# A change to a kernel

A Trainium2 kernel in Tile for eight cores. Each change is traced through the code before it is run; then its result is given, and at the end why.

## The inputs

The reference program's inputs, by name, type and shape, before any split over the cores:

~~~text
x: bfloat16 [32, 512, 64]
adj: bfloat16 [512, 512]
L0_gnn_weight_self: bfloat16 [64, 64]
L0_gnn_weight_neighbor: bfloat16 [64, 64]
L0_gnn_bias: bfloat16 [64]
L1_gnn_net_params: bfloat16 [8192]
L2_gnn_W: bfloat16 [64, 64]
L2_gnn_a: bfloat16 [128]
L3_gnn_Wh: bfloat16 [8, 64, 128]
L3_gnn_bh: bfloat16 [8, 128]
L3_gnn_W_out: bfloat16 [1024, 64]
L3_gnn_b_out: bfloat16 [64]
~~~

## The kernel

This version passes the check below.

~~~python
from concourse import mybir, bass
from concourse.masks import make_identity
F32 = mybir.dt.float32
BF = mybir.dt.bfloat16
F16 = mybir.dt.float16
AF = mybir.ActivationFunctionType
ALU = mybir.AluOpType
AX = mybir.AxisListType
P = 128
T = 4
N = 512
F = 64
H = 8
D = 128
NB = 4
BIG2 = -9000000000000000.0
BIG3 = -1e16
def input_shard_spec():
    return {"x": (("core_a", "core_b", "hbm"), None, None)}
def kernel(tc, ins, outs):
    nc = tc.nc
    V, S, G, PE = nc.vector, nc.scalar, nc.gpsimd, nc.tensor
    out = outs[0]
    with (
        tc.sbuf_pool(name="const", bufs=1) as cp,
        tc.sbuf_pool(name="state", bufs=1) as sp,
        tc.sbuf_pool(name="work", bufs=2) as wp,
        tc.sbuf_pool(name="small", bufs=4) as mp,
        tc.psum_pool(name="ps_s", bufs=5) as ps_s,
        tc.psum_pool(name="ps_a", bufs=2) as ps_a,
        tc.psum_pool(name="ps_o", bufs=1) as ps_o,
    ):
        S.preload_act_table_set("natural_log_exp_and_others")
        adjn = wp.tile([P, T, N], BF, name="pts", bufs=3)
        nc.sync.dma_start(out=adjn[:], in_=ins["adj"][:, :].rearrange("(p t) m -> p t m", t=T))
        xin = cp.tile([P, NB, T, F], BF, name="xin")
        nc.gpsimd.dma_start(out=xin[:], in_=ins["x"][:, :, :].rearrange("b (p t) f -> p b t f", t=T))
        bWs = cp.tile([P, 2, F], BF, name="bWs")
        bWn = cp.tile([P, 2, F], BF, name="bWn")
        bW1 = cp.tile([P, 2, 2, F], BF, name="bW1")
        V.memset(bWs[:], 0.0)
        V.memset(bWn[:], 0.0)
        V.memset(bW1[:], 0.0)
        npv = ins["L1_gnn_net_params"][:].rearrange("(l f g) -> f l g", l=2, f=F)
        WhP = cp.tile([P, H // 2, D], BF, name="WhP")
        WhZ = cp.tile([P, H // 2, 2, D], BF, name="WhZ")
        G.memset(WhZ[:], 0.0)
        wv = ins["L3_gnn_Wh"][:, :, :].rearrange("(i two) c d -> two c i d", two=2)
        b0 = cp.tile([1, 2, F], BF, name="b0")
        b0v = ins["L0_gnn_bias"][:].rearrange("(o f) -> o f", o=1)
        for h in range(2):
            sl = slice(h * F, (h + 1) * F)
            nc.sync.dma_start(out=bWs[sl, h, :], in_=ins["L0_gnn_weight_self"][:, :])
            nc.sync.dma_start(out=bWn[sl, h, :], in_=ins["L0_gnn_weight_neighbor"][:, :])
            nc.sync.dma_start(out=b0[:, h, :], in_=b0v)
        for h in range(2):
            nc.sync.dma_start(out=bW1[h * F:(h + 1) * F, :, h, :], in_=npv)
        W2 = cp.tile([F, F], BF, name="W2")
        nc.sync.dma_start(out=W2[:], in_=ins["L2_gnn_W"][:, :])
        a2 = cp.tile([F, 2], BF, name="a2")
        with nc.allow_non_contiguous_dma("small"):
            nc.sync.dma_start(out=a2[:], in_=ins["L2_gnn_a"][:].rearrange("(k f) -> f k", k=2))
        for h in range(2):
            nc.sync.dma_start(out=WhP[h * F:(h + 1) * F, :, :], in_=wv[h])
            nc.sync.dma_start(out=WhZ[h * F:(h + 1) * F, :, h, :], in_=wv[h])
        bhn = cp.tile([H, D], BF, name="bhn")
        nc.sync.dma_start(out=bhn[:], in_=ins["L3_gnn_bh"][:, :])
        Wout = cp.tile([P, H, F], BF, name="Wout")
        nc.sync.dma_start(out=Wout[:], in_=ins["L3_gnn_W_out"][:, :].rearrange("(h d) f -> d h f", h=H))
        bout = cp.tile([P, F], BF, name="bout")
        nc.sync.dma_start(out=bout[:], in_=ins["L3_gnn_b_out"][:].rearrange("(o f) -> o f", o=1).to_broadcast([P, F]))
        idf = cp.tile([P, P], F32, name="idf")
        make_identity(nc, idf[:])
        idb = cp.tile([P, P], BF, name="idb")
        V.tensor_copy(idb[:], idf[:])
        idh = cp.tile([P, P], F16, name="idh")
        V.tensor_copy(idh[:], idf[:])
        ones = cp.tile([1, P], BF, name="ones")
        V.memset(ones[:], 1.0)
        eps = cp.tile([P, 1], F32, name="eps")
        V.memset(eps[:], 1e-5)
        adjv = adjn[:].rearrange("p t (q j) -> p t j q", j=T)
        adjT = cp.tile([P, T, N], BF, name="adjT")
        for j in range(T):
            pt = ps_s.tile([P, 2 * N], BF, name="pq")
            for t in range(T):
                PE.transpose(pt[:, t * P:(t + 1) * P], adjv[:, t, j, :], idb[:])
            if j % 2:
                V.tensor_copy(adjT[:, j, :], pt[:, 0:N])
            else:
                S.copy(adjT[:, j, :], pt[:, 0:N])
        adjp = cp.tile([P, T, N], BF, name="adjp")
        mask3 = wp.tile([P, T, N], F16, name="p", bufs=3)
        mask3b = cp.tile([P, T, N], BF, name="mask3b")
        adjm = cp.tile([P, T, N], BF, name="adjm")
        mb2 = cp.tile([P, T, N], BF, name="mb2")
        nid = cp.tile([P, P], BF, name="nid")
        W2T = cp.tile([P, 2, F], BF, name="W2T")
        wa1 = cp.tile([P, 2], F16, name="wa1")
        wa2 = cp.tile([P, 2, P], F16, name="wa2")
        bhT = cp.tile([P, H], F32, name="bhT")
        crow = cp.tile([1, F], BF, name="crow")
        M = cp.tile([P, H // 2, F], BF, name="M")
        A = cp.tile([P, H // 2, P], BF, name="A")
        G.memset(A[:], 0.0)
        rhs = [[cp.tile([P, 8, N], F16, name="rhs%d%d" % (k, e)) for e in range(2)] for k in range(2)]
        Z = [[cp.tile([P, N], BF, name="z%d%d" % (k, e)) for e in range(2)] for k in range(2)]
        def setup_l2():
            for t in range(T):
                V.tensor_copy(adjp[:, t, :].rearrange("p (j q) -> p j q", j=T), adjv[:, t])
            V.tensor_scalar(mb2[:], adjp[:], 0.0, BIG2, ALU.is_le, ALU.mult)
            G.memset(W2T[:], 0.0)
            G.memset(wa1[:], 0.0)
            W2d = wp.tile([F, 2, F], BF, name="W2d", bufs=1)
            G.tensor_copy(W2d[:], W2[:].unsqueeze(1).to_broadcast([F, 2, F]))
            pt = ps_s.tile([P, 2 * N], BF, name="pq")
            PE.transpose(pt[:, 0:F], W2d[:].rearrange("o k f -> o (k f)"), idb[0:F, 0:F])
            S.copy(W2T[0:F, 0, :], pt[0:F, 0:F])
            S.copy(W2T[F:P, 1, :], pt[F:P, 0:F])
            pa = ps_s.tile([P, N], F32, name="pq")
            PE.matmul(pa[:, 0:2], W2d[:].rearrange("o k f -> o (k f)"), a2[:], start=True, stop=True)
            S.copy(wa1[0:F, 0:1], pa[0:F, 0:1])
            S.copy(wa1[F:P, 1:2], pa[F:P, 0:1])
            wa2c = mp.tile([P, 1], F32, name="wa2c", bufs=1)
            S.copy(wa2c[:], pa[:, 1:2])
            G.memset(wa2[:], 0.0)
            for b in range(2):
                sl = slice(b * F, (b + 1) * F)
                G.tensor_copy(wa2[sl, b, :], wa2c[sl].to_broadcast([F, P]))
        def setup_l3():
            V.tensor_scalar(mask3[:], adjp[:], 0.0, None, ALU.is_equal)
            V.tensor_scalar(nid[:], idf[:], BIG3, None, ALU.mult)
            for k in range(2):
                for e in range(2):
                    dst = slice(F, P) if e == 0 else slice(0, F)
                    rv = rhs[k][e][dst, :, :].rearrange("p (t o) n -> p t o n", o=2)
                    for o in range(2):
                        nc.sync.dma_start(out=rv[:, :, o, :], in_=mask3[o * F:(o + 1) * F, :, :])
                    lo = F if e == 0 else 0
                    V.tensor_copy(Z[k][e][dst, :].rearrange("p (k n) -> p k n", n=F),
                                  nid[dst, lo:lo + F].unsqueeze(1).to_broadcast([F, 8, F]))
            V.tensor_scalar(mask3b[:], adjp[:], 0.0, None, ALU.is_equal)
            V.tensor_tensor(adjm[:], adjp[:], mask3b[:], ALU.add)
            pt = ps_s.tile([P, 2 * N], BF, name="pq")
            PE.transpose(pt[:, 0:H], bhn[:], idb[0:H, 0:H])
            bhb = mp.tile([P, H], BF, name="bhb", bufs=1)
            V.tensor_copy(bhb[:], pt[:, 0:H])
            V.tensor_scalar(bhT[:], pt[:, 0:H], 0.99, None, ALU.mult)
            pa = ps_s.tile([P, N], F32, name="pq")
            for h in range(H):
                PE.matmul(pa[0:1, 0:F], bhb[:, h:h + 1], Wout[:, h, :], start=(h == 0), stop=(h == H - 1))
            V.tensor_scalar(crow[:], pa[0:1, 0:F], 0.01, None, ALU.mult)
            pt = ps_s.tile([P, 2 * N], BF, name="pq")
            for i in range(H // 2):
                PE.transpose(pt[:, i * P:(i + 1) * P], WhP[:, i, :], idb[:])
            wt = wp.tile([P, N], BF, name="wt", bufs=1)
            V.tensor_copy(wt[:], pt[:, 0:N])
            pa = ps_s.tile([P, N], F32, name="pq")
            pm = ps_s.tile([P, N], F32, name="pq")
            for h in range(H):
                w = wt[:, h * F:(h + 1) * F]
                PE.matmul(pa[0:F, h * F:(h + 1) * F], w, w, start=True, stop=True)
                PE.matmul(pm[(h % 2) * F:(h % 2 + 1) * F, (h // 2) * F:(h // 2 + 1) * F], w, Wout[:, h, :], start=True, stop=True)
            V.tensor_copy(A[0:F].rearrange("c i d -> c (i d)"), pa[0:F, :])
            V.tensor_scalar(M[:].rearrange("p i f -> p (i f)"), pm[:, 0:H // 2 * F], 0.01, None, ALU.mult)
        def layernorm(xv, hv, nb):
            g = nb * T
            st = mp.tile([P, g, 6], F32, name="ln_s")
            mv = mp.tile([P, nb, T, 2], F32, name="ln_m")
            for b in range(nb):
                for t in range(T):
                    V.bn_stats(st[:, b * T + t, :], xv[:, b, t, :])
            for b in range(nb):
                for t in range(T):
                    V.bn_aggr(mv[:, b, t, :], st[:, b * T + t, :])
            lv = mp.tile([P, g], F32, name="ln_l")
            S.activation(lv[:].rearrange("p (b t) -> p b t", t=T), mv[:, :, :, 1], AF.Ln, bias=eps[:])
            r = mp.tile([P, g], F32, name="ln_r")
            S.activation(r[:], lv[:], AF.Exp, scale=-0.5)
            c = wp.tile([P, g, F], F32, name="ln_c")
            V.tensor_tensor(c[:].rearrange("p (b t) f -> p b t f", t=T), xv,
                            mv[:, :, :, 0:1].to_broadcast([P, nb, T, F]), ALU.subtract)
            for b in range(nb):
                V.scalar_tensor_tensor(hv[:, b], c[:, b * T:(b + 1) * T, :], 0.0,
                                       r[:, b * T:(b + 1) * T].unsqueeze(2).to_broadcast([P, T, F]), ALU.max, ALU.mult)
        def transpose_pair(src, dst, idn, dt):
            pt = ps_a.tile([P, 2 * N], dt, name="pa")
            for t in range(T):
                PE.transpose(pt[:, t * P:(t + 1) * P], src[:, t, :], idn[:])
            V.tensor_copy(dst[:], pt[:, 0:N])
        def normalise(po, dst):
            r = mp.tile([P, T], F32, name="rec")
            V.reciprocal(r[:], po[:, :, F])
            V.tensor_tensor(dst, po[:, :, 0:F], r[:].unsqueeze(2).to_broadcast([P, T, F]), ALU.mult)
        def adj_mul(h):
            pa = ps_a.tile([P, N], F32, name="pa")
            for j in range(T):
                PE.matmul(pa[:], h[:, j, :], adjT[:, j, :], start=(j == 0), stop=(j == T - 1))
            return pa
        def prologue(k):
            xv = xin[:, 2 * k:2 * k + 2]
            yield
            h = wp.tile([P, T, 2, F], F16, name="h")
            layernorm(xv, h[:].rearrange("p t b f -> p b t f"), 2)
            h2d = h[:].rearrange("p t b f -> p t (b f)")
            hT = wp.tile([P, N], F16, name="hT")
            transpose_pair(h2d, hT, idh, F16)
            pa = adj_mul(h2d)
            ts = wp.tile([P, N], F16, name="ts")
            S.copy(ts[:], pa[:])
            po = ps_s.tile([P, T, 2, F], F32, name="pq")
            for t in range(T):
                o = po[:, t].rearrange("p b f -> p (b f)")
                PE.matmul(o, hT[:, t * P:(t + 1) * P], bWs[:].rearrange("p b f -> p (b f)"), start=True, stop=False)
                PE.matmul(o, ts[:, t * P:(t + 1) * P], bWn[:].rearrange("p b f -> p (b f)"), start=False, stop=False)
                PE.matmul(o, ones[:], b0[:].rearrange("p b f -> p (b f)"), start=False, stop=True)
            x1 = sp.tile([P, 2, T, F], F32, name="x1_%d" % k)
            V.tensor_tensor(x1[:], xv, po[:].rearrange("p t b f -> p b t f"), ALU.add)
            yield
            h = wp.tile([P, T, 2, F], F16, name="h")
            layernorm(x1[:], h[:].rearrange("p t b f -> p b t f"), 2)
            pa = adj_mul(h[:].rearrange("p t b f -> p t (b f)"))
            ts = wp.tile([P, N], F16, name="ts")
            S.copy(ts[:], pa[:])
            po = ps_s.tile([P, T, 2, F], F32, name="pq")
            for t in range(T):
                PE.matmul(po[:, t].rearrange("p b f -> p (b f)"), ts[:, t * P:(t + 1) * P],
                          bW1[:, 0].rearrange("p b f -> p (b f)"), start=True, stop=True)
            yield
            z = wp.tile([P, T, P], BF, name="z")
            S.activation(z[:], po[:].rearrange("p t b f -> p t (b f)"), AF.Relu)
            pa = adj_mul(z)
            tz = wp.tile([P, N], BF, name="tz")
            S.copy(tz[:], pa[:])
            po = ps_s.tile([P, T, 2, F], F32, name="pq")
            for t in range(T):
                PE.matmul(po[:, t].rearrange("p b f -> p (b f)"), tz[:, t * P:(t + 1) * P],
                          bW1[:, 1].rearrange("p b f -> p (b f)"), start=True, stop=True)
            x2 = sp.tile([P, 2, T, F], F32, name="x2_%d" % k)
            for b in range(2):
                V.scalar_tensor_tensor(x2[:, b], po[:, :, b, :], 0.0, x1[:, b], ALU.max, ALU.add)
            yield
            h = wp.tile([P, T, 2, F], F16, name="h")
            layernorm(x2[:], h[:].rearrange("p t b f -> p b t f"), 2)
            hT = wp.tile([P, N], F16, name="hT")
            transpose_pair(h[:].rearrange("p t b f -> p t (b f)"), hT, idh, F16)
            po = ps_s.tile([P, T, 2, F], F32, name="pq")
            for t in range(T):
                PE.matmul(po[:, t].rearrange("p b f -> p (b f)"), hT[:, t * P:(t + 1) * P],
                          W2T[:].rearrange("p b f -> p (b f)"), start=True, stop=True)
            wh = wp.tile([P, 2, T, F + 1], F16, name="wh")
            G.memset(wh[:, :, :, F:F + 1], 1.0)
            S.copy(wh[:, :, :, 0:F].rearrange("p b t f -> p t b f"), po[:])
            pe1 = ps_s.tile([P, T, 2], F32, name="pq")
            for t in range(T):
                PE.matmul(pe1[:, t, :], hT[:, t * P:(t + 1) * P], wa1[:], start=True, stop=True)
            e1 = mp.tile([P, 2, T], F32, name="e1")
            V.tensor_copy(e1[:].rearrange("p b t -> p t b"), pe1[:])
            x3 = sp.tile([P, 2, T, F], F32, name="x3_%d" % k)
            st[k] = (x2, hT, wh, e1, x3)
            yield
        tasks = {}
        def add(slot, fn, prio=3):
            tasks.setdefault(slot, []).append((prio, fn))
        taken = set()
        def add_back(u, g, rv, done):
            while taken & {g, g + 1, g + 2}:
                g += 1
            taken.update((g, g + 1, g + 2))
            def av(ts):
                if 0 in ts:
                    u.po = ps_o.tile([P, T, F + 1], F32, name="po")
                for t in ts:
                    for j in range(T):
                        PE.matmul(u.po[:, t, :], u.pts[:, t * T + j, :], rv()[:, j, :], start=(j == 0), stop=(j == T - 1))
            add(g, lambda: av((0, 1)))
            add(g + 1, lambda: av((2,)))
            add(g + 2, lambda: (av((3,)), done()))
            return g
        def add_transpose(u, g, dma):
            if dma:
                def go():
                    u.pts = wp.tile([P, T * T, P], F16, name="pts", bufs=3)
                    nc.sync.dma_start_transpose(out=u.pts[:], in_=u.p[:].rearrange("p t m -> p (t m)"))
                add(g, go, 2)
                return g + 6
            def half(v):
                if v == 0:
                    u.pts = wp.tile([P, T * T, P], F16, name="pts", bufs=3)
                pt = ps_s.tile([P, 2 * N], F16, name="pq")
                for c in range(8):
                    t, j = 2 * v + c // T, c % T
                    PE.transpose(pt[:, c * P:(c + 1) * P], u.p[:, t, j * P:(j + 1) * P], idh[:])
                dv = u.pts[:, 8 * v:8 * v + 8, :].rearrange("p c n -> p (c n)")
                if v:
                    S.copy(dv, pt[:])
                else:
                    V.tensor_copy(dv, pt[:])
            add(g, lambda: half(0))
            add(g + 2, lambda: half(1))
            return g + 3
        class Obj:
            pass
        def soft(u, t):
            if t == 0:
                u.p = wp.tile([P, T, N], F16, name="p", bufs=3)
            pq = u.pq[t]
            mx = mp.tile([P, 1], F32, name="mx", bufs=8)
            V.tensor_tensor_reduce(pq[:], pq[:], adjm[:, t, :], 1.0, -3.0e38, ALU.mult, ALU.max, mx[:])
            nm = mp.tile([P, 1], F32, name="nm", bufs=8)
            G.tensor_scalar(nm[:], mx[:], -1.0, None, ALU.mult)
            S.activation(u.p[:, t, :], pq[:], AF.Exp, bias=nm[:])
        LEAD = 2
        def l2_unit(b, g, dma):
            u = Obj()
            x2, hT, wh, e1, x3 = st[b // 2]
            e1 = e1[:, b % 2]
            x2, x3, wh = x2[:, b % 2], x3[:, b % 2], wh[:, b % 2]
            def pre():
                u.pb = ps_a.tile([P, N], F32, name="pa")
                PE.matmul(u.pb[:], wa2[:, b % 2, :], hT[:], start=True, stop=True)
                u.lg = [wp.tile([P, N], F32, name="lg", bufs=7) for t in range(T)]
                u.mx = mp.tile([P, T], F32, name="mx2")
            def mid():
                m1 = mp.tile([P, T], F32, name="m1")
                V.tensor_tensor(m1[:], u.mx[:], e1, ALU.add)
                m2 = mp.tile([P, T], F32, name="m2")
                V.scalar_tensor_tensor(m2[:], m1[:], 0.2, m1[:], ALU.mult, ALU.max)
                u.c1 = mp.tile([P, T], F32, name="c1")
                V.tensor_tensor(u.c1[:], e1, m2[:], ALU.subtract)
                u.c2 = mp.tile([P, T], F32, name="c2")
                V.scalar_tensor_tensor(u.c2[:], e1, 0.2, m2[:], ALU.mult, ALU.subtract)
                u.p = wp.tile([P, T, N], F16, name="p", bufs=3)
            def ex(t):
                p2 = wp.tile([P, N], F16, name="p2")
                S.activation(u.p[:, t, :], u.lg[t][:], AF.Exp, bias=u.c1[:, t:t + 1])
                S.activation(p2[:], u.lg[t][:], AF.Exp, bias=u.c2[:, t:t + 1], scale=0.2)
                V.tensor_tensor(u.p[:, t, :], u.p[:, t, :], p2[:], ALU.max)
            def done():
                hp = wp.tile([P, T, F], F32, name="hp")
                normalise(u.po, hp[:])
                mn = wp.tile([P, T, F], F32, name="mn")
                V.tensor_scalar(mn[:], hp[:], 0.0, None, ALU.min)
                S.activation(mn[:], mn[:], AF.Exp)
                V.scalar_tensor_tensor(x3, hp[:], 0.0, x2, ALU.max, ALU.add)
                V.scalar_tensor_tensor(x3, mn[:], -1.0, x3, ALU.add, ALU.add)
            add(g - LEAD, pre, 0)
            for t in range(T):
                add(g + t, lambda t=t: V.tensor_tensor_reduce(u.lg[t][:], u.pb[:], mb2[:, t, :], 1.0, -3.0e38, ALU.add, ALU.max, u.mx[:, t:t + 1]), 1)
                add(g + T + t, lambda t=t: ex(t), 1)
            add(g + T - 1, mid, 2)
            add_back(u, add_transpose(u, g + 2 * T - 1, dma), lambda: wh, done)
        Bs = {}
        def l3_start(bi, g):
            B = Bs[bi] = Obj()
            B.x3 = st[bi // 2][4][:, bi % 2]
            B.R = rhs[bi % 2]
            def s0():
                B.h = wp.tile([P, T, F + 1], F16, name="h3", bufs=3)
                G.memset(B.h[:, :, F:F + 1], 1.0)
                layernorm(B.x3.unsqueeze(1), B.h[:, :, 0:F].unsqueeze(1), 1)
                B.hh = wp.tile([P, T, 2, F], F16, name="hh")
                G.tensor_copy(B.hh[:], B.h[:, :, 0:F].unsqueeze(2).to_broadcast([P, T, 2, F]))
            def s1():
                B.hT = wp.tile([P, N], F16, name="hT3")
                transpose_pair(B.hh[:].rearrange("p t b f -> p t (b f)"), B.hT, idh, F16)
                for e in range(2):
                    sl = slice(e * F, (e + 1) * F)
                    nc.sync.dma_start(out=B.R[e][sl, :, :], in_=B.hT[sl, :].unsqueeze(1).to_broadcast([F, 8, N]))
                B.cat = wp.tile([P, H, N], BF, name="cat")
                B.oT = [wp.tile([P, N], F16, name="oT", bufs=8) for i in range(H // 2)]
                B.on = {}
            add(g, s0)
            add(g + 3, s1)
        def l3_q(bi, i, g):
            B = Bs[bi]
            def go():
                zz = Z[i % 2]
                pa = ps_a.tile([P, N], F32, name="pa")
                PE.matmul(pa[:], A[:, i, :], B.hT[:], start=True, stop=True)
                zs = wp.tile([P, N], BF, name="zs")
                S.copy(zs[:], pa[:])
                G.tensor_copy(zz[0][0:F, :], zs[0:F, :])
                G.tensor_copy(zz[1][F:P, :], zs[F:P, :])
            add(g, go)
        def head_unit(bi, hd, g, dma):
            B = Bs[bi]
            u = Obj()
            u.pq = {}
            i, e = hd // 2, hd % 2
            def scores(t):
                zz = Z[i % 2][e]
                pq = u.pq[t] = ps_s.tile([P, N], F32, name="pq")
                for o in range(2):
                    blk = 2 * t + o
                    PE.matmul(pq[o * F:(o + 1) * F, :], zz[:, blk * F:(blk + 1) * F], B.R[e][:, blk, :], start=True, stop=True)
            def done():
                if e == 0:
                    B.on[i] = wp.tile([P, T, 2, F], F16, name="on")
                normalise(u.po, B.on[i][:, :, e, :])
            def ot():
                transpose_pair(B.on[i][:].rearrange("p t b f -> p t (b f)"), B.oT[i], idh, F16)
            def wh(k):
                pa = ps_a.tile([P, N], F32, name="pa")
                PE.matmul(pa[:], WhZ[:, i, k, :], B.oT[i][:], start=True, stop=True)
                S.activation(B.cat[:, 2 * i + k, :], pa[:], AF.Relu, bias=bhT[:, 2 * i + k:2 * i + k + 1], scale=0.99)
            if e == 0:
                l3_q(bi, i, g - 7)
            for t in range(T):
                add(g + t - t % 2 - LEAD, lambda t=t: scores(t), 0)
                add(g + t, lambda t=t: soft(u, t), 1)
            gb = add_transpose(u, g + T - 1, dma)
            gb = add_back(u, gb, lambda: B.h, done)
            if e == 1:
                add(gb + 4, ot)
                add(gb + 6, lambda: wh(0))
                add(gb + 7, lambda: wh(1))
            return gb + 8
        def out_pre(bi, g):
            B = Bs[bi]
            def h2(t):
                if t == 0:
                    B.ph = ps_a.tile([P, T, F], F32, name="pa")
                tl = slice(t * P, (t + 1) * P)
                PE.matmul(B.ph[:, t, :], ones[:], crow[:], start=True, stop=False)
                for i in range(H // 2):
                    PE.matmul(B.ph[:, t, :], B.oT[i][:, tl], M[:, i, :], start=False, stop=False)
                for hd in range(H):
                    PE.matmul(B.ph[:, t, :], B.cat[:, hd, tl], Wout[:, hd, :], start=False, stop=(hd == H - 1))
            def split():
                hl = B.hl = wp.tile([P, T, 3, F], BF, name="hl")
                B.hv = wp.tile([P, T, F + 1], BF, name="hv")
                G.memset(B.hv[:, :, F:F + 1], 1.0)
                V.tensor_copy(hl[:, :, 0, :], B.ph[:])
                V.tensor_tensor(hl[:, :, 1, :], B.ph[:], hl[:, :, 0, :], ALU.subtract)
                G.tensor_copy(hl[:, :, 2, :], hl[:, :, 0, :])
                G.tensor_copy(B.hv[:, :, 0:F], hl[:, :, 0, :])
            def tr(k):
                x = wp.tile([P, N], BF, name="t%d" % k)
                transpose_pair(B.hl[:, :, k:k + 2, :].rearrange("p t b f -> p t (b f)"), x, idb, BF)
                if k == 0:
                    B.t1 = x
                else:
                    B.t2 = x
            for t in range(T):
                add(g + t, lambda t=t: h2(t))
            add(g + T, split)
            add(g + T + 1, lambda: tr(0))
            add(g + T + 2, lambda: tr(1))
            return g + T + 3
        def out_unit(bi, g, dma, ob):
            B = Bs[bi]
            u = Obj()
            u.pq = {}
            def scores(t):
                pq = u.pq[t] = ps_s.tile([P, N], F32, name="pq")
                tl = slice(t * P, (t + 1) * P)
                PE.matmul(pq[:], nid[:], mask3b[:, t, :], start=True, stop=False)
                PE.matmul(pq[:], B.t1[0:F, tl], B.t1[0:F, :], start=False, stop=False)
                PE.matmul(pq[:], B.t1[:, tl], B.t2[:], start=False, stop=True)
            def done():
                y = wp.tile([P, T, F], F32, name="y")
                normalise(u.po, y[:])
                V.tensor_tensor(y[:], y[:], bout[:].unsqueeze(1).to_broadcast([P, T, F]), ALU.add)
                yl = wp.tile([P, T, F], F32, name="yl")
                V.scalar_tensor_tensor(yl[:], y[:], 0.01, y[:], ALU.mult, ALU.max)
                V.tensor_tensor(ob.rearrange("p (t f) -> p t f", t=T), yl[:], B.x3, ALU.add)
            for t in range(T):
                add(g + t - t % 2 - LEAD, lambda t=t: scores(t), 0)
                add(g + t, lambda t=t: soft(u, t), 1)
            gb = add_transpose(u, g + T - 1, dma)
            gb = add_back(u, gb, lambda: B.hv, done)
            return gb + 3
        st = {}
        pros = [prologue(0), prologue(1)]
        for stage in range(5):
            for pr in pros:
                next(pr)
            if stage == 1:
                setup_l2()
            if stage == 2:
                setup_l3()
        obs = [sp.tile([P, NB - 1, T * F], BF, name="ob0"), sp.tile([P, 1, T * F], BF, name="ob1")]
        evs = [sp.tile([P, 8, NB - 1, T * F], BF, name="ev0"), sp.tile([P, 8, 1, T * F], BF, name="ev1")]
        ov = out[:, :, :].rearrange("(r b) (p t) f -> p r b (t f)", b=NB, t=T)
        g = LEAD
        for b in range(NB):
            l2_unit(b, g, True)
            g += T
        l3_start(0, LEAD + 17)
        g = LEAD + 17 + 12
        ready = {}
        for b in range(NB):
            dma = b < NB - 1
            for hd in range(H):
                if b > 0 and hd == 6:
                    assert ready[b - 1] <= g - LEAD, (ready, g)
                    out_unit(b - 1, g, True, obs[0][:, b - 1, :])
                    g += T
                if hd == 3 and b < NB - 1:
                    l3_start(b + 1, g)
                last = head_unit(b, hd, g, dma)
                g += T
            ready[b] = out_pre(b, last)
        g = ready[NB - 1] + LEAD
        out_unit(NB - 1, g, False, obs[1][:, 0, :])
        ET = mybir.EngineType
        with tc.manual_schedule(engines={ET.PE, ET.DVE, ET.Activation, ET.Pool}):
            for slot in sorted(tasks):
                for _, fn in sorted(tasks[slot], key=lambda z: z[0]):
                    fn()
        for k, (b0_, nb) in enumerate(((0, NB - 1), (NB - 1, 1))):
            ev = evs[k]
            with tc.collective(replica_groups=[list(range(8))], shared_outs=[ev[:]], sems=1) as cc:
                (recv,) = cc.sems
                cc.remote_dma_broadcast_einops(ev[:].rearrange("p r b f -> p r (b f)"), obs[k][:].rearrange("p b f -> p (b f)"),
                                               remote_sem=recv, repeat="R p f -> S p R f")
                cc.wait_inc(recv, 16, acquire=[ev[:]])
            for b in range(nb):
                nc.sync.dma_start(out=ov[:, :, b0_ + b, :], in_=ev[:, :, b, :])
~~~

## The check

Each version is built for the chip and then run in the instruction-level simulator with its race detector on. The run must end, and the outputs must be finite and agree with the reference within bounds. A version can fail by a data race, a semaphore race, a deadlock, NaN or inf, wrong values, a read of memory that it has not written, or a refusal by the build. The simulator fills memory that was never written with NaN and refuses most reads of bytes that still belong to an earlier tile. Tile gives a tile its slot at its first write; tiles of one tag take their slots in the order in which the code first writes them, while other ready work may be reordered; a deadlock over slots is found when the kernel is built.

## Change 1, to the kernel above

~~~diff
--- before.py
+++ after.py
@@ -31,7 +31,7 @@
         tc.psum_pool(name="ps_o", bufs=1) as ps_o,
     ):
         S.preload_act_table_set("natural_log_exp_and_others")
-        adjn = wp.tile([P, T, N], BF, name="pts", bufs=3)
+        adjn = wp.tile([P, T, N], BF, name="pts", bufs=4)
         nc.sync.dma_start(out=adjn[:], in_=ins["adj"][:, :].rearrange("(p t) m -> p t m", t=T))
         xin = cp.tile([P, NB, T, F], BF, name="xin")
         nc.gpsimd.dma_start(out=xin[:], in_=ins["x"][:, :, :].rearrange("b (p t) f -> p b t f", t=T))
@@ -90,7 +90,7 @@
             else:
                 S.copy(adjT[:, j, :], pt[:, 0:N])
         adjp = cp.tile([P, T, N], BF, name="adjp")
-        mask3 = wp.tile([P, T, N], F16, name="p", bufs=3)
+        mask3 = wp.tile([P, T, N], F16, name="p", bufs=4)
         mask3b = cp.tile([P, T, N], BF, name="mask3b")
         adjm = cp.tile([P, T, N], BF, name="adjm")
         mb2 = cp.tile([P, T, N], BF, name="mb2")
@@ -164,6 +164,9 @@
             V.tensor_copy(A[0:F].rearrange("c i d -> c (i d)"), pa[0:F, :])
             V.tensor_scalar(M[:].rearrange("p i f -> p (i f)"), pm[:, 0:H // 2 * F], 0.01, None, ALU.mult)
         def layernorm(xv, hv, nb):
+            for _ in ln_steps(xv, hv, nb):
+                pass
+        def ln_steps(xv, hv, nb):
             g = nb * T
             st = mp.tile([P, g, 6], F32, name="ln_s")
             mv = mp.tile([P, nb, T, 2], F32, name="ln_m")
@@ -173,6 +176,7 @@
             for b in range(nb):
                 for t in range(T):
                     V.bn_aggr(mv[:, b, t, :], st[:, b * T + t, :])
+            yield
             lv = mp.tile([P, g], F32, name="ln_l")
             S.activation(lv[:].rearrange("p (b t) -> p b t", t=T), mv[:, :, :, 1], AF.Ln, bias=eps[:])
             r = mp.tile([P, g], F32, name="ln_r")
@@ -180,9 +184,11 @@
             c = wp.tile([P, g, F], F32, name="ln_c")
             V.tensor_tensor(c[:].rearrange("p (b t) f -> p b t f", t=T), xv,
                             mv[:, :, :, 0:1].to_broadcast([P, nb, T, F]), ALU.subtract)
+            yield
             for b in range(nb):
                 V.scalar_tensor_tensor(hv[:, b], c[:, b * T:(b + 1) * T, :], 0.0,
                                        r[:, b * T:(b + 1) * T].unsqueeze(2).to_broadcast([P, T, F]), ALU.max, ALU.mult)
+            yield
         def transpose_pair(src, dst, idn, dt):
             pt = ps_a.tile([P, 2 * N], dt, name="pa")
             for t in range(T):
@@ -280,13 +286,13 @@
         def add_transpose(u, g, dma):
             if dma:
                 def go():
-                    u.pts = wp.tile([P, T * T, P], F16, name="pts", bufs=3)
+                    u.pts = wp.tile([P, T * T, P], F16, name="pts", bufs=4)
                     nc.sync.dma_start_transpose(out=u.pts[:], in_=u.p[:].rearrange("p t m -> p (t m)"))
                 add(g, go, 2)
-                return g + 6
+                return g + 7
             def half(v):
                 if v == 0:
-                    u.pts = wp.tile([P, T * T, P], F16, name="pts", bufs=3)
+                    u.pts = wp.tile([P, T * T, P], F16, name="pts", bufs=4)
                 pt = ps_s.tile([P, 2 * N], F16, name="pq")
                 for c in range(8):
                     t, j = 2 * v + c // T, c % T
@@ -303,7 +309,7 @@
             pass
         def soft(u, t):
             if t == 0:
-                u.p = wp.tile([P, T, N], F16, name="p", bufs=3)
+                u.p = wp.tile([P, T, N], F16, name="p", bufs=4)
             pq = u.pq[t]
             mx = mp.tile([P, 1], F32, name="mx", bufs=8)
             V.tensor_tensor_reduce(pq[:], pq[:], adjm[:, t, :], 1.0, -3.0e38, ALU.mult, ALU.max, mx[:])
@@ -330,26 +336,31 @@
                 V.tensor_tensor(u.c1[:], e1, m2[:], ALU.subtract)
                 u.c2 = mp.tile([P, T], F32, name="c2")
                 V.scalar_tensor_tensor(u.c2[:], e1, 0.2, m2[:], ALU.mult, ALU.subtract)
-                u.p = wp.tile([P, T, N], F16, name="p", bufs=3)
+                u.p = wp.tile([P, T, N], F16, name="p", bufs=4)
             def ex(t):
                 p2 = wp.tile([P, N], F16, name="p2")
                 S.activation(u.p[:, t, :], u.lg[t][:], AF.Exp, bias=u.c1[:, t:t + 1])
                 S.activation(p2[:], u.lg[t][:], AF.Exp, bias=u.c2[:, t:t + 1], scale=0.2)
                 V.tensor_tensor(u.p[:, t, :], u.p[:, t, :], p2[:], ALU.max)
             def done():
-                hp = wp.tile([P, T, F], F32, name="hp")
-                normalise(u.po, hp[:])
-                mn = wp.tile([P, T, F], F32, name="mn")
-                V.tensor_scalar(mn[:], hp[:], 0.0, None, ALU.min)
-                S.activation(mn[:], mn[:], AF.Exp)
-                V.scalar_tensor_tensor(x3, hp[:], 0.0, x2, ALU.max, ALU.add)
-                V.scalar_tensor_tensor(x3, mn[:], -1.0, x3, ALU.add, ALU.add)
+                u.hp = wp.tile([P, T, F], F32, name="hp")
+                normalise(u.po, u.hp[:])
+                u.mn = wp.tile([P, T, F], F32, name="mn")
+                V.tensor_scalar(u.mn[:], u.hp[:], 0.0, None, ALU.min)
+            def done2():
+                S.activation(u.mn[:], u.mn[:], AF.Exp)
+                V.scalar_tensor_tensor(x3, u.hp[:], 0.0, x2, ALU.max, ALU.add)
+            def done3():
+                V.scalar_tensor_tensor(x3, u.mn[:], -1.0, x3, ALU.add, ALU.add)
             add(g - LEAD, pre, 0)
             for t in range(T):
                 add(g + t, lambda t=t: V.tensor_tensor_reduce(u.lg[t][:], u.pb[:], mb2[:, t, :], 1.0, -3.0e38, ALU.add, ALU.max, u.mx[:, t:t + 1]), 1)
                 add(g + T + t, lambda t=t: ex(t), 1)
             add(g + T - 1, mid, 2)
-            add_back(u, add_transpose(u, g + 2 * T - 1, dma), lambda: wh, done)
+            gb = add_back(u, add_transpose(u, g + 2 * T - 1, dma), lambda: wh, done)
+            add(gb + 3, done2)
+            add(gb + 5, done3)
+            return gb + 6
         Bs = {}
         def l3_start(bi, g):
             B = Bs[bi] = Obj()
@@ -358,7 +369,12 @@
             def s0():
                 B.h = wp.tile([P, T, F + 1], F16, name="h3", bufs=3)
                 G.memset(B.h[:, :, F:F + 1], 1.0)
-                layernorm(B.x3.unsqueeze(1), B.h[:, :, 0:F].unsqueeze(1), 1)
+                B.ln = ln_steps(B.x3.unsqueeze(1), B.h[:, :, 0:F].unsqueeze(1), 1)
+                next(B.ln)
+            def s0b():
+                next(B.ln)
+            def s0c():
+                next(B.ln)
                 B.hh = wp.tile([P, T, 2, F], F16, name="hh")
                 G.tensor_copy(B.hh[:], B.h[:, :, 0:F].unsqueeze(2).to_broadcast([P, T, 2, F]))
             def s1():
@@ -371,18 +387,22 @@
                 B.oT = [wp.tile([P, N], F16, name="oT", bufs=8) for i in range(H // 2)]
                 B.on = {}
             add(g, s0)
-            add(g + 3, s1)
+            add(g + 1, s0b)
+            add(g + 3, s0c)
+            add(g + 5, s1)
         def l3_q(bi, i, g):
             B = Bs[bi]
             def go():
-                zz = Z[i % 2]
                 pa = ps_a.tile([P, N], F32, name="pa")
                 PE.matmul(pa[:], A[:, i, :], B.hT[:], start=True, stop=True)
-                zs = wp.tile([P, N], BF, name="zs")
-                S.copy(zs[:], pa[:])
-                G.tensor_copy(zz[0][0:F, :], zs[0:F, :])
-                G.tensor_copy(zz[1][F:P, :], zs[F:P, :])
+                B.zs = wp.tile([P, N], BF, name="zs")
+                S.copy(B.zs[:], pa[:])
+            def put(e, c):
+                sl, cl = slice(e * F, (e + 1) * F), slice(c * N // 2, (c + 1) * N // 2)
+                G.tensor_copy(Z[i % 2][e][sl, cl], B.zs[sl, cl])
             add(g, go)
+            for k in range(4):
+                add(g + 2 + k, lambda k=k: put(k // 2, k % 2), 2)
         def head_unit(bi, hd, g, dma):
             B = Bs[bi]
             u = Obj()
@@ -405,7 +425,7 @@
                 PE.matmul(pa[:], WhZ[:, i, k, :], B.oT[i][:], start=True, stop=True)
                 S.activation(B.cat[:, 2 * i + k, :], pa[:], AF.Relu, bias=bhT[:, 2 * i + k:2 * i + k + 1], scale=0.99)
             if e == 0:
-                l3_q(bi, i, g - 7)
+                l3_q(bi, i, g - 9)
             for t in range(T):
                 add(g + t - t % 2 - LEAD, lambda t=t: scores(t), 0)
                 add(g + t, lambda t=t: soft(u, t), 1)
@@ -428,26 +448,27 @@
                 for hd in range(H):
                     PE.matmul(B.ph[:, t, :], B.cat[:, hd, tl], Wout[:, hd, :], start=False, stop=(hd == H - 1))
             def split():
-                hl = B.hl = wp.tile([P, T, 3, F], BF, name="hl")
+                hl = B.hl = wp.tile([P, T, 2, 2, F], BF, name="hl")
                 B.hv = wp.tile([P, T, F + 1], BF, name="hv")
                 G.memset(B.hv[:, :, F:F + 1], 1.0)
-                V.tensor_copy(hl[:, :, 0, :], B.ph[:])
-                V.tensor_tensor(hl[:, :, 1, :], B.ph[:], hl[:, :, 0, :], ALU.subtract)
-                G.tensor_copy(hl[:, :, 2, :], hl[:, :, 0, :])
-                G.tensor_copy(B.hv[:, :, 0:F], hl[:, :, 0, :])
+                V.tensor_copy(hl[:, :, 0, 0, :], B.ph[:])
+                V.tensor_tensor(hl[:, :, 1, 0, :], B.ph[:], hl[:, :, 0, 0, :], ALU.subtract)
+                G.tensor_copy(hl[:, :, :, 1, :], hl[:, :, :, 0, :])
+                G.tensor_copy(B.hv[:, :, 0:F], hl[:, :, 0, 0, :])
+                B.t = {}
             def tr(k):
-                x = wp.tile([P, N], BF, name="t%d" % k)
-                transpose_pair(B.hl[:, :, k:k + 2, :].rearrange("p t b f -> p t (b f)"), x, idb, BF)
-                if k == 0:
-                    B.t1 = x
-                else:
-                    B.t2 = x
+                x = B.t[k] = wp.tile([P, N], BF, name="t%d" % k)
+                pt = ps_a.tile([P, 2 * N], BF, name="pa")
+                for t in range(T):
+                    off = (1, 0, 2)[k] * F
+                    PE.transpose(pt[:, t * P:(t + 1) * P], B.hl[:, t].rearrange("p k o f -> p (k o f)")[:, off:off + P], idb[:])
+                V.tensor_copy(x[:], pt[:, 0:N])
             for t in range(T):
                 add(g + t, lambda t=t: h2(t))
             add(g + T, split)
-            add(g + T + 1, lambda: tr(0))
-            add(g + T + 2, lambda: tr(1))
-            return g + T + 3
+            for k in range(3):
+                add(g + T + 2 + k, lambda k=k: tr(k))
+            return g + T + 5
         def out_unit(bi, g, dma, ob):
             B = Bs[bi]
             u = Obj()
@@ -456,15 +477,15 @@
                 pq = u.pq[t] = ps_s.tile([P, N], F32, name="pq")
                 tl = slice(t * P, (t + 1) * P)
                 PE.matmul(pq[:], nid[:], mask3b[:, t, :], start=True, stop=False)
-                PE.matmul(pq[:], B.t1[0:F, tl], B.t1[0:F, :], start=False, stop=False)
-                PE.matmul(pq[:], B.t1[:, tl], B.t2[:], start=False, stop=True)
+                PE.matmul(pq[:], B.t[0][:, tl], B.t[1][:], start=False, stop=False)
+                PE.matmul(pq[:], B.t[0][:, tl], B.t[2][:], start=False, stop=True)
             def done():
                 y = wp.tile([P, T, F], F32, name="y")
                 normalise(u.po, y[:])
-                V.tensor_tensor(y[:], y[:], bout[:].unsqueeze(1).to_broadcast([P, T, F]), ALU.add)
+                add(gb + 3, lambda: V.tensor_tensor(y[:], y[:], bout[:].unsqueeze(1).to_broadcast([P, T, F]), ALU.add))
                 yl = wp.tile([P, T, F], F32, name="yl")
-                V.scalar_tensor_tensor(yl[:], y[:], 0.01, y[:], ALU.mult, ALU.max)
-                V.tensor_tensor(ob.rearrange("p (t f) -> p t f", t=T), yl[:], B.x3, ALU.add)
+                add(gb + 4, lambda: V.scalar_tensor_tensor(yl[:], y[:], 0.01, y[:], ALU.mult, ALU.max))
+                add(gb + 5, lambda: V.tensor_tensor(ob.rearrange("p (t f) -> p t f", t=T), yl[:], B.x3, ALU.add))
             for t in range(T):
                 add(g + t - t % 2 - LEAD, lambda t=t: scores(t), 0)
                 add(g + t, lambda t=t: soft(u, t), 1)
@@ -484,16 +505,17 @@
         evs = [sp.tile([P, 8, NB - 1, T * F], BF, name="ev0"), sp.tile([P, 8, 1, T * F], BF, name="ev1")]
         ov = out[:, :, :].rearrange("(r b) (p t) f -> p r b (t f)", b=NB, t=T)
         g = LEAD
+        x3_ready = {}
         for b in range(NB):
-            l2_unit(b, g, True)
+            x3_ready[b] = l2_unit(b, g, True)
             g += T
-        l3_start(0, LEAD + 17)
-        g = LEAD + 17 + 12
+        l3_start(0, x3_ready[0])
+        g = x3_ready[0] + 16
         ready = {}
         for b in range(NB):
             dma = b < NB - 1
             for hd in range(H):
-                if b > 0 and hd == 6:
+                if b > 0 and hd == 7:
                     assert ready[b - 1] <= g - LEAD, (ready, g)
                     out_unit(b - 1, g, True, obs[0][:, b - 1, :])
                     g += T
@@ -506,9 +528,11 @@
         out_unit(NB - 1, g, False, obs[1][:, 0, :])
         ET = mybir.EngineType
         with tc.manual_schedule(engines={ET.PE, ET.DVE, ET.Activation, ET.Pool}):
-            for slot in sorted(tasks):
-                for _, fn in sorted(tasks[slot], key=lambda z: z[0]):
+            slot = 0
+            while slot <= max(tasks):
+                for _, fn in sorted(tasks.get(slot, ()), key=lambda z: z[0]):
                     fn()
+                slot += 1
         for k, (b0_, nb) in enumerate(((0, NB - 1), (NB - 1, 1))):
             ev = evs[k]
             with tc.collective(replica_groups=[list(range(8))], shared_outs=[ev[:]], sems=1) as cc:
~~~

### Trace

1. Hunks in order.
   - `pts` (the `adjn` alias too) and `p` (`mask3` too): bufs 3 to 4.
   - `layernorm` becomes a driver of the generator `ln_steps`, which has three yields.
   - `add_transpose`, DMA path: returns `g + 7`.
   - L2 `done` splits into `done`, `done2`, `done3`, using tags `hp` and `mn`.
   - `l3_start`: `s0`, `s0b`, `s0c`, `s1` at g, g+1, g+3, g+5.
   - `l3_q`: keeps `B.zs` and writes `Z` with four `put` copies. Its start moves from g-7 to g-9.
   - `out_pre`: `hl` is [P,4,2,2,64]. There are three transposes into new tags `t0`, `t1`, `t2`.
   - `out_unit`: scores use `B.t`, and `done` adds tasks while the loop runs.
   - The driver uses `x3_ready`, places the out unit at `hd == 7`, and walks `tasks` with a while loop.

2. Does `ln_steps` run whole in both uses? `layernorm` exhausts it. L3 calls `next(B.ln)` three times: statistics, then `c`, then `hv`. The third call stops at the last `yield`, after both `scalar_tensor_tensor` lines are issued. `G.tensor_copy(B.hh[:], B.h...)` follows in `s0c`, so its source is written.

3. Does `done` adding tasks lose any? It runs at slot gb+2, where `gb` is already the value returned by `add_back`. It adds gb+3, gb+4 and gb+5, and `max(tasks)` is evaluated on every trip. `y` is written by `normalise` first, then updated in place; `yl` is written at gb+4 and read at gb+5. The last out unit therefore also finishes `obs[1]` before the collective. Nothing is lost.

4. L2 slots: unit 0 has g=2 and its DMA transpose at slot 9. `add_back` gets 16, so `done` is at 18, `done2` at 19, `done3` at 21, and `x3_ready[0]` = 22. `l3_start(0, 22)` reads `B.x3` at 22, after slot 21. Unit 3 has g=14, gb=28 and `done3` at 33; `l3_start(3)` is far later. `hp` and `mn` have two buffers; the next unit writes them at 22, while `mn` of unit 0 is last read at 21. No slot is short.

5. `Z` writes: the first head has g = 22+16 = 38, so `go` is at 29 and the `put`s are at 31 to 34. `B.hT` is written at 27 by `s1`. Scores of e=0 are at 36 and 38; those of e=1 at 40 and 42. The next user of `Z[0]` is pair 2 with g=54, whose `put`s are at 47 to 50, after 42. `B.zs` is replaced by the next `go` at 37, after 34. Columns 0:256 and 256:512 of each half are both covered. Later batch: `l3_start(b+1)` is at the g of hd 3, `s1` at +5, and the first `go` at +20-9 = +11 or later. The reads follow the writes.

6. `out_pre` algebra: flattened `k o f` gives hi, hi, lo, lo. Offsets 64, 0 and 128 give (hi,lo), (hi,hi) and (lo,lo). `B.t[0]` against `B.t[1]` gives hi·hi + lo·hi, and against `B.t[2]` gives hi·lo + lo·lo. The full product results. All four blocks are written: `[:, :, 0, 0]` and `[:, :, 1, 0]` by Vector, `[:, :, :, 1]` by GpSimd. GpSimd touches only SBUF here, as it must.

7. Assertion `ready[b - 1] <= g - LEAD`: for the last head of a batch at g7, gb = g7+10, `last` = g7+18 and ready = g7+18+9 = g7+27. The out unit at `hd == 7` of the next batch has g = g7+4+28 = g7+32, and 30 ≥ 27. It holds.

8. `pts` rotation: writes come every 4 slots, at g+3; reads end at g+12. A fifth write is at g+19. For the last batch, `dma=False` asks for gb = g+6, and `taken` pushes hd 0 by 3 slots, hd 1 by 2, hd 2 by 1 and hd 3 by none. Releases still precede the fifth write in code order. The inserted DMA out unit takes g+10 to g+12 and hd 7 moves to g+13; `ot` follows its returned gb. No wait cycle appears.

9. Does SBUF hold the growth? Per partition:
   - `pts` +4096, `p` +4096;
   - `hl` 1536 to 2048, twice: +1024;
   - `t0`, `t1` become three tags: +2048.
   
   Growth is 11264 bytes, not small, so the total is formed.

10. Const pool:
    - `xin` 2048, `bWs`, `bWn`, `bW1` 1024, `WhP` 1024, `WhZ` 2048: 6144;
    - `b0` 256, `W2` 128, `a2` 4, `bhn` 256, `Wout` 1024, `bout` 128: 7940;
    - `idf`, `idb`, `idh`, `ones`, `eps` 1284: 9224;
    - `adjT`, `adjp`, `mask3b`, `adjm`, `mb2` 20480: 29704;
    - `nid`, `W2T`, `wa1`, `wa2`, `bhT`, `crow`, `M`, `A` 2724: 32428;
    - `rhs` 4 × 8192: 65196; `Z` 4 × 1024: 69292.
    
    State pool: `x1`, `x2`, `x3` 12288, `ob` 2048, `ev` 16384: 30720.

11. Work pool after the change:
    - `pts` 16384, `p` 16384, `W2d` 256, `wt` 1024: 34048;
    - `ln_c` 4096; `h`, `hT`, `ts`, `z`, `tz` 10240; `wh` 2080: 50464;
    - `lg` 7 × 2048, `p2` 2048, `hp`, `mn` 4096: 70944;
    - `h3` 1560, `hh`, `hT3` 4096, `cat` 16384, `oT` 8192: 101176;
    - `zs`, `on` 4096, `hl` 4096, `hv` 1040, `t0` to `t2` 6144, `y`, `yl` 4096: 120648.
    
    Small pool, unpadded: `ln_s` 768, `ln_m` 256, `ln_l`, `ln_r` 256, `rec` 64, `e1` 128, `mx`, `nm` 64, the five [P,4] tags 320, the rest 20: 1876.

12. Total after: 69292 + 30720 + 120648 + 1876 = 222536 bytes. Before: 222536 - 11264 = 211272. The Trainium skill's SBUF page gives 224 KiB active per partition, less 16 KiB of descriptor scratch, about 208 KiB = 212992 bytes usable. The earlier version sits 1720 bytes under that, consistent with its passing. The new one stands 9544 bytes over it. It would fit if the scratch were not reserved, since 229376 is the whole active size. This kernel does issue `nc.gpsimd.dma_start`, whose descriptors need that scratch. The tags all belong to pools opened together in one `with`, so no printed line lets one region reuse another.

13. Weighing: schedule, dependencies, algebra and the assertion all close, and step 12 is the one fault. It would be met when pools are laid out, before any instruction runs. The doubt is whether the builder's actual limit is the 208 KiB figure; the printed lines do not show it. The forecast is a refusal for lack of SBUF space, with a pass the alternative if the reserve is smaller.

Verdict before the run: the build refuses it (chance of passing: 40 in 100).

### Result

The version was refused by the build.

~~~text
ValueError: Not enough space for pool "work" with 117.96875 kb per partition, max_allocated=0 in MemoryType.SB. There was 110.09375 kb per partition left
Pool allocated at kernel.py:34
~~~

## Trying a fix

Step 12 found it. Pool "work" asks 117.96875 kb, step 11's 120648 bytes plus 152 of padding on `wh`, `h3`, `hv`; 110.09375 are left, 8064 bytes short. A repair must free up to the 11264 bytes of growth; `cat` and `oT` hold idle buffers.

~~~diff
--- before.py
+++ after.py
@@ -384,6 +384,6 @@
                     sl = slice(e * F, (e + 1) * F)
                     nc.sync.dma_start(out=B.R[e][sl, :, :], in_=B.hT[sl, :].unsqueeze(1).to_broadcast([F, 8, N]))
-                B.cat = wp.tile([P, H, N], BF, name="cat")
-                B.oT = [wp.tile([P, N], F16, name="oT", bufs=8) for i in range(H // 2)]
+                B.cat = wp.tile([P, H, N], BF, name="cat", bufs=1)
+                B.oT = [wp.tile([P, N], F16, name="oT", bufs=5) for i in range(H // 2)]
                 B.on = {}
             add(g, s0)
~~~

One `cat` saves 8192 bytes and three fewer `oT` 3072: exactly the 11264 of growth, so "small" fits as before. With G a later batch's first g, the old `h2` reads end at G+17. The new `cat` is first written at G+18 or later. The last batch writes one `oT` at G+16, into the fifth buffer, and its second at G+22. The margin of one slot is thin but ordered, so a slot deadlock is unlikely. Chance of passing: 90 in 100.

The patched version passed the check.

The run confirms that the patched version fits and passes the check; it was not run on a chip. The patch cures the fault by returning the 11264 bytes and keeps every part of change 1. It gives up the second `cat` buffer and three `oT` buffers, so a batch's first `cat` write must follow the previous batch's `h2` reads. The two reductions were tested only together.

## Why change 1 failed

The deciding rule comes from how pools allocate: a tag costs `bufs` slots of its largest tile, padded to 32 bytes, whatever share of those slots is in use at once, and the tags of all open pools share one partition's space. Before the change the work pool took 109536 bytes, which left room for the small pool. No instruction order plays a part in the refusal.

On a chip. The build refuses this version, so no program exists and nothing reaches a chip.

The trace in hindsight. Step 12 decided it, from the growth of 11264 in step 9, which recounts correctly. Several totals omit padding. Step 10's "69292" should be 69376: `a2`, `eps` and `wa1` pad by 28 each. Step 11's "120648" should be 120800: `h3`, `hv` and `wh` pad by 72, 48 and 32. Step 12's 222536 and 211272, and so its "1720 bytes under" and "9544 bytes over", share that omission: padded, the totals are 223648 and 212384, which is 10656 over 208 KiB and 608 under it. Padded to 32 bytes, the small pool takes 2752, not 1876. The passing work pool leaves 3200, so about 448 remain after it. The failing version needed 8064 back for the work pool alone and 10816 with the small pool.

Step 13's doubt about the limit is settled: padded const and state, 100096, plus 112736 left make 212832, 160 below 208 KiB; the printed lines do not explain those 160. Two details elsewhere are false without touching the verdict: in step 1 only `t2` is a new tag, since `t0` and `t1` existed before, and in step 2 the L3 use has `nb` of 1, so its third `next` issues one `scalar_tensor_tensor`, not two. The refusal left the scheduling steps untested; the patched version keeps change 1's slot numbers and algebra and passes, which bears out their conclusions.

To carry over. When a change raises `bufs`, adds tags or enlarges a tag's largest tile while SBUF is nearly full, add up all open pools with each tile padded to 32 bytes and compare the sum with the usable 208 KiB, of which this build gave 160 bytes less.
